# A change to a kernel

A Trainium2 kernel in raw Bass. Each change is traced through the code before it is run; then its result is given, and at the end why.

## The inputs

From the reference program:

~~~python
kernel_name = 'mk_gps_d4_gnn_r32_3acf6d'
~~~

The reference program's inputs, by name, type and shape:

~~~text
x: float32 [3125, 256]
src: int32 [50000]
dst: int32 [50000]
edge_weight: float32 [50000]
node_vec: float32 [3125]
L0_gnn_weight: float32 [256, 256]
L0_gnn_bias: float32 [256]
L0_mix_Wq: float32 [256, 256]
L0_mix_bq: float32 [256]
L0_mix_Wk: float32 [256, 256]
L0_mix_bk: float32 [256]
L0_mix_Wv: float32 [256, 256]
L0_mix_bv: float32 [256]
L0_mix_Wo: float32 [256, 256]
L0_mix_bo: float32 [256]
L0_mix_W1: float32 [256, 1024]
L0_mix_b1: float32 [1024]
L0_mix_W2: float32 [1024, 256]
L0_mix_b2: float32 [256]
L0_mix_ln1_g: float32 [256]
L0_mix_ln1_b: float32 [256]
L0_mix_ln2_g: float32 [256]
L0_mix_ln2_b: float32 [256]
L0_ffn_Wr: float32 [256, 8]
L0_ffn_br: float32 [8]
L0_ffn_W1: float32 [8, 256, 256]
L0_ffn_b1: float32 [8, 256]
L0_ffn_g1: float32 [8, 256]
L0_ffn_be1: float32 [8, 256]
L0_ffn_m1: float32 [8, 256]
L0_ffn_v1: float32 [8, 256]
L0_ffn_W2: float32 [8, 256, 256]
L0_ffn_b2: float32 [8, 256]
L0_ffn_g2: float32 [8, 256]
L0_ffn_be2: float32 [8, 256]
L0_ffn_m2: float32 [8, 256]
L0_ffn_v2: float32 [8, 256]
L0_ffn_Wo: float32 [8, 256, 256]
L0_ffn_bo: float32 [8, 256]
L1_gnn_W1: float32 [512, 256]
L1_gnn_a_src1: float32 [1, 4, 128]
L1_gnn_a_dst1: float32 [1, 4, 128]
L1_gnn_b1: float32 [512]
L1_gnn_W2: float32 [256, 512]
L1_gnn_a_src2: float32 [1, 1, 256]
L1_gnn_a_dst2: float32 [1, 1, 256]
L1_gnn_b2: float32 [256]
L1_mix_kln_weight: float32 [8, 1, 32]
L1_mix_kln_bias: float32 [8, 1, 32]
L1_mix_vln_weight: float32 [8, 1, 32]
L1_mix_vln_bias: float32 [8, 1, 32]
L1_ffn_Wr: float32 [256, 8]
L1_ffn_W1s: float32 [256, 1024]
L1_ffn_b1s: float32 [1024]
L1_ffn_W2s: float32 [1024, 256]
L1_ffn_b2s: float32 [256]
L1_ffn_W1p: float32 [8, 256, 1024]
L1_ffn_b1p: float32 [8, 1024]
L1_ffn_W2p: float32 [8, 1024, 256]
L1_ffn_b2p: float32 [8, 256]
L2_gnn_W1: float32 [256, 256]
L2_gnn_a_src1: float32 [4, 64]
L2_gnn_a_dst1: float32 [4, 64]
L2_gnn_b1: float32 [256]
L2_gnn_W2: float32 [256, 256]
L2_gnn_a_src2: float32 [1, 256]
L2_gnn_a_dst2: float32 [1, 256]
L2_gnn_b2: float32 [256]
L2_mix_t: float32 [4]
L2_mix_w_qkv: float32 [256, 384]
L2_mix_mem_kv: float32 [2, 4, 32, 4]
L2_mix_w_out: float32 [128, 256]
L2_mix_b_out: float32 [256]
L2_mix_g_out: float32 [256]
L2_mix_g_pre: float32 [256]
L2_ffn_attention_mask: float32 [8, 1, 1, 128]
L2_ffn_wr: float32 [256, 1]
L2_ffn_br: float32 [1]
L2_ffn_w1: float32 [256, 1024]
L2_ffn_b1: float32 [1024]
L2_ffn_w2: float32 [1024, 256]
L2_ffn_b2: float32 [256]
L3_gnn_gat_w: float32 [256, 256]
L3_gnn_gat_a_src: float32 [4, 64]
L3_gnn_gat_a_tgt: float32 [4, 64]
L3_gnn_gat_b: float32 [256]
L3_gnn_ln_local_g: float32 [256]
L3_gnn_ln_local_b: float32 [256]
L3_gnn_ln_global_g: float32 [256]
L3_gnn_ln_global_b: float32 [256]
L3_gnn_ln2_g: float32 [256]
L3_gnn_ln2_b: float32 [256]
L3_gnn_in_proj_w: float32 [512, 256]
L3_gnn_conv_w: float32 [256, 4]
L3_gnn_conv_b: float32 [256]
L3_gnn_x_proj_w: float32 [48, 256]
L3_gnn_dt_proj_w: float32 [256, 16]
L3_gnn_dt_proj_b: float32 [256]
L3_gnn_A_log: float32 [256, 16]
L3_gnn_D_param: float32 [256]
L3_gnn_out_proj_w: float32 [256, 256]
L3_gnn_wl: float32 [256, 256]
L3_gnn_wg: float32 [256, 256]
L3_gnn_ff1_w: float32 [512, 256]
L3_gnn_ff1_b: float32 [512]
L3_gnn_ff2_w: float32 [256, 512]
L3_gnn_ff2_b: float32 [256]
L3_mix_Wq: float32 [256, 256]
L3_mix_Wk: float32 [256, 256]
L3_mix_Wv: float32 [256, 256]
L3_mix_Wm: float32 [256, 256]
L3_mix_W1: float32 [512, 512]
L3_mix_W2: float32 [512, 256]
L3_mix_g1: float32 [256]
L3_mix_b1: float32 [256]
L3_mix_g2: float32 [256]
L3_mix_b2: float32 [256]
L3_ffn_gate_w: float32 [256, 8]
L3_ffn_gate_b: float32 [8]
L3_ffn_w1: float32 [8, 256, 1024]
L3_ffn_b1: float32 [8, 1024]
L3_ffn_w2: float32 [8, 1024, 256]
L3_ffn_b2: float32 [8, 256]
~~~

## The kernel

This version passes the check below. Parts that the changes do not touch are left out, as marked.

~~~python
from contextlib import ExitStack
import concourse.bass as bass
from concourse import mybir
from concourse.alu_op_type import AluOpType as ALU
F32 = mybir.dt.float32
BF16 = mybir.dt.bfloat16
I32 = mybir.dt.int32
ACT = mybir.ActivationFunctionType
AX = mybir.AxisListType
ts = bass.ts
N = 3125
E = 50000
# ... lines 13 to 24 left out
HB, TB = 3, 4
NG = -(-((E + T * (EB * 128 - 1)) // (EB * 128)) // 8) * 8
ET = NG * EB
# ... lines 28 to 71 left out
def norm_cols(nc, G, src, dst, gain=None, shift=None, add=None, unbounded=False):
    C = dst if add is None else src
    by_pool = () if gain is not None and add is None else (1, 4) if gain is None else (0, 1, 2, 3)
    with Stage(nc) as s:
# ... lines 76 to 86 left out
        def times_root(eng, i, to):
            return eng.tensor_tensor(to[:, :, ts(i, CW)], C[:, :, ts(i, CW)],
# ... lines 89 to 268 left out
def rms_cols(nc, G, src, dst, gain, add=None):
    with Stage(nc) as s:
# ... lines 271 to 276 left out
        with nc.Block() as block:
# ... lines 278 to 306 left out
            def _(v):
                c = Chain(v, steps)
                for i in range(NCH):
# ... lines 310 to 313 left out
                    to = dst if add is None else tmp
# ... lines 315 to 323 left out
def dense_cols(nc, G, src, kc, w, mo, out, bias=None, func=ACT.Identity, add=None, kp=128, mp=128):
    NB = min(mo, 4)
    with Stage(nc) as s:
        W = s.sb("W", [kp, kc, mo * mp])
        B = bias if bias is not None else s.sb("B", [mp, mo])
        loaded, mm_done, out_done, zeroed = [s.sem(x) for x in ("loaded", "mm", "out", "zeroed")]
        with nc.Block() as block:
# ... lines 331 to 334 left out
            def _(pe):
                pe.wait_ge(loaded, 16)
                for i in range(NCH):
                    for m in range(mo):
                        pe.wait_ge(out_done, i * mo + m + 1)
                        for k in range(kc):
                            mm = pe.matmul(G.PS[0:mp, m % NB, 0:CW], W[:, k, ts(m, mp)], src[:, k, ts(i, CW)],
                                           start=(k == 0), stop=(k == kc - 1))
                        mm.then_inc(mm_done, 1)
            def evacuate(eng, one):
                eng.sem_inc(out_done, NB)
# ... lines 346 to 352 left out
            if add is not None:
                @block.vector
                def _(v):
                    evacuate(v, lambda i, m: v.scalar_tensor_tensor(
                        out=out[:, m, ts(i, CW)], in0=G.PS[0:mp, m % NB, 0:CW], scalar=B[:, m:m + 1],
                        in1=add[:, m, ts(i, CW)], op0=ALU.add, op1=ALU.add))
            else:
                @block.scalar
                def _(act):
                    evacuate(act, lambda i, m: act.activation(
                        out[:, m, ts(i, CW)], G.PS[0:mp, m % NB, 0:CW], func, bias=B[:, m:m + 1]))
def project_rows(nc, G, src, kc, parts, M, dst, bias=(), kp=128, mul=None, store=None, norm_of=None):
    with Stage(nc) as s:
        W = s.sb("W", [kp, kc, M])
        B = s.sb("B", [P, M]) if bias else None
# ... lines 368 to 370 left out
        with nc.Block() as block:
# ... lines 372 to 407 left out
            def _(v):
# ... lines 409 to 412 left out
                for i in range(T // U):
                    for u in range(U):
                        t = i * U + u
                        v.wait_ge(mm_done, U + t + 1)
                        to = dst[:, ts(t, 1), :].rearrange("p a m -> p (a m)")
                        if bias:
                            ins = v.tensor_tensor(to, G.PS[0:P, u, 0:M], B[:, :], ALU.add)
                        elif mul is not None:
                            ins = v.tensor_scalar(to, G.PS[0:P, u, 0:M], mul[:, ts(t, 1)], None, ALU.mult)
                        else:
                            ins = v.tensor_copy(to, G.PS[0:P, u, 0:M])
                        ins.then_inc(out_done, 1)
def rows_to_cols(nc, G, rows, M, dst, add=False):
# ... lines 426 to 537 left out
def ffn(nc, G, src, kc, w1, b1, w2, b2, F, func, out, base=None, chunks=range(NCH), weights=None, load=True, beside=Idle(), late=False):
    MH = F // 128
    with Stage(nc) as s:
# ... lines 541 to 543 left out
        Y = s.sb("Y", [128, KD, CW])
        up_done, h_done, down_done, y_done, out_done = [s.sem(x) for x in ("up", "h", "down", "y", "out")]
        with nc.Block() as block:
# ... lines 547 to 599 left out
            def _(v):
# ... lines 601 to 603 left out
                for i, c in enumerate(chunks):
                    if not late:
                        v.wait_ge(down_done, 4 + (i + 1) * MH)
                        for o in range(KD):
                            to = Y[:, o, :] if base is not False else out[:, o, ts(c, CW)]
                            ins = v.tensor_scalar(to, G.PS[:, 4 + o, 0:CW], b2[:, o:o + 1], None, ALU.add)
# ... lines 610 to 654 left out
def finish(nc, G, src, out):
    with Stage(nc) as s:
        rows = s.sb("rows", [P, T, D])
        by_row = src[:, :, 0:N].rearrange("p m (q t) -> p m q t", t=T)
        stored, turned, out_done = [s.sem(x) for x in ("stored", "turned", "out")]
        def store(eng, j):
            for i in range(j, T // U, 2):
                eng.wait_ge(out_done, (i + 1) * U)
                eng.dma_start(out.rearrange("(p t) d -> p t d", t=T)[:, i * U:(i + 1) * U, :],
                              rows[:, i * U:(i + 1) * U, :]).then_inc(stored, 16)
        with nc.Block() as block:
            @block.sync
            def _(sp):
                store(sp, 0)
                sp.wait_ge(stored, 16 * (T // U))
            @block.scalar
            def _(act):
                store(act, 1)
                act.wait_ge(stored, 16 * (T // U))
            @block.tensor
            def _(pe):
                for t in range(T):
                    if t >= 6:
                        pe.wait_ge(out_done, t - 5)
                    for m in range(KD):
                        mm = pe.transpose(G.PS[0:P, t % 6, ts(m, 128)], by_row[:, m, :, t], G.ident[:, :])
                    mm.then_inc(turned, 1)
            @block.vector
            def _(v):
                for t in range(T):
                    v.wait_ge(turned, t + 1)
                    v.tensor_copy(rows[:, t, :], G.PS[0:P, t % 6, 0:D]).then_inc(out_done, 1)
# ... lines 687 to 876 left out
def experts_ffn(nc, G, w1, b1, w2, b2, F, func, n, S, NT, tile_expert):
    MH, RB = F // 128, S // 128
    with Stage(nc) as s:
# ... lines 880 to 882 left out
        H, Y = s.sb("H", [128, MH, S]), [s.sb(f"Y{j}", [128, RB, D]) for j in range(2)]
# ... lines 884 to 1016 left out
def bn_ffn(nc, G, I, out, n_exp=8):
    names = ["W1", "W2", "Wo"]
    w = [I["L0_ffn_" + x] for x in names]
    with Stage(nc) as s:
# ... lines 1021 to 1027 left out
        Y = s.sb("Y", [128, KD, CW])
# ... lines 1029 to 1127 left out
class Ranking(Idle):
# ... lines 1129 to 1160 left out
    def vector_first(self, v):
# ... lines 1162 to 1164 left out
        self.finish(v)
# ... lines 1166 to 1169 left out
    def finish(self, v):
        c, part = self.c, self.part
        c(v.tensor_tensor(part[:, 0:2, :], part[:, 0:2, :], part[:, 2:4, :], ALU.add))
        c(v.tensor_tensor(self.dst[:, :], part[:, 0, :], part[:, 1, :], ALU.add))
# ... lines 1174 to 1203 left out
def top_k_ffn(nc, G, I):
    kept = N // 2 - 1
    with Stage(nc) as s:
# ... lines 1207 to 1211 left out
        Y = s.sb("Y", [128, KD, NC])
# ... lines 1213 to 1221 left out
def elu_like(nc, x, n, plus_one, add=None):
# ... lines 1223 to 1343 left out
def key_value_sums(nc, G, wk, wv, bk, bv, kv, ksum):
    V0, RS = D, 4
    with Stage(nc) as s:
        W = s.sb("W", [128, KD, 2 * D])
        B = s.sb("B", [P, 2 * D]) if bk is not None else None
# ... lines 1349 to 1356 left out
        with nc.Block() as block:
# ... lines 1358 to 1393 left out
            def _(v):
# ... lines 1395 to 1409 left out
                def finish(t):
                    r = R[t % RS]
                    v.wait_ge(exp_done, t + 1)
                    v.wait_ge(moved, t + 1)
                    v.scalar_tensor_tensor(out=r[:, 0:D], in0=r[:, 0:D], scalar=0.0, in1=low[t % RS][:, :],
                                           op0=ALU.max, op1=ALU.add).then_inc(key_done, 1)
# ... lines 1416 to 1418 left out
                for t in range(T):
                    evacuate(t)
                    if t >= 1:
                        finish(t - 1)
                finish(T - 1)
# ... lines 1424 to 1486 left out
        attend_cols(nc, G, G.xn, kv, None, o, add=G.xn)
        add_cols(nc, flat3(G.xT), flat3(o))
def mix2(nc, G, I):
    p = lambda n: I["L2_mix_" + n]
    HID = 128
    with Stage(nc) as s:
# ... lines 1493 to 1496 left out
        with Stage(nc) as s2:
            R = s2.sb("R", [P, T, 3 * HID])
            sums = s2.sb("sums", [128, 1, 128])
# ... lines 1500 to 1551 left out
            outer_sums(nc, G, R[:, :, HID:2 * HID], R[:, :, 2 * HID:3 * HID], ctxm, sums, kb=1,
                       extra=(mem[:, 0, :], mem[:, 1, :]))
            def divide(c, v):
                c(v.tensor_reduce(part[:, :], sums[:, 0, :], AX.X, ALU.max))
# ... lines 1556 to 1916 left out
def edge_views(nc, G):
    MAGIC = 12582912.0
    with Stage(nc) as s:
# ... lines 1920 to 1930 left out
        with nc.Block() as block:
            @block.vector
            def _(v):
# ... lines 1934 to 1960 left out
                for to, at in ((G.in_first, 0), (G.in_last, 127)):
                    c(v.tensor_tensor(eq[:, :, :], dstT[:, :, :], dstT[:, :, at:at + 1].to_broadcast([TT, CT, 128]), ALU.is_equal))
                    c(v.tensor_scalar(to[:, :, :], eq[:, :, :], -1.0, -NEG, ALU.add, ALU.mult))
# ... lines 1964 to 2015 left out
def edge_weights(nc, G, AL, H, TW, loops, everywhere, sums, spare=None):
# ... lines 2017 to 2019 left out
    with Stage(nc) as s:
# ... lines 2021 to 2028 left out
        Z, B = [s.sb(x, [TT, CT, H, 128]) for x in ("Z", "B")]
# ... lines 2030 to 2045 left out
        with nc.Block() as block:
            @block.gpsimd
            def _(pool):
# ... lines 2049 to 2058 left out
                if sums:
                    for g in range(sums.slots):
                        if g >= 2:
                            sums.landed(pool, g - 2)
                        sums.gather(pool, g)
# ... lines 2064 to 2245 left out
class EdgeSums:
    def __init__(self, G, s, table, W, H, TW, acc, slots, room=None, bank=0, banks=None, split=None):
# ... lines 2248 to 2259 left out
        self.hot = [s.sb(f"hot{j}", [128, TB, P]) for j in range(HB)]
# ... lines 2261 to 2279 left out
    def one_hots(self, v, b):
        if b >= HB:
            v.wait_ge(self.summed, (b - HB + 1) * TB)
        v.tensor_tensor(self.hot[b % HB][:, :, :], self.G.iota[:, :].unsqueeze(1).to_broadcast([128, TB, P]),
                        self.G.edges[:, b * TB:(b + 1) * TB, 2:3].bitcast(F32).to_broadcast([128, TB, P]),
                        ALU.is_equal).then_inc(self.hot_done, 1)
    def scale(self, v, b):
        if not self.H:
            return
        g, n = b * TB, self.split
        u = g % self.slots
        if g >= self.slots:
            v.wait_ge(self.summed, g + TB - self.slots)
        v.tensor_copy(self.R[:, u:u + TB, self.W:self.WH], self.TW[:, g:g + TB, :]).then_inc(self.tails, 1)
        if n:
            for j in range(TB):
                self.landed(v, g + j)
            r = self.R[:, u:u + TB, 0:n * self.C].rearrange("p t (h c) -> p t h c", h=n)
            v.tensor_tensor(r, r, self.TW[:, g:g + TB, 0:n].unsqueeze(3).to_broadcast([128, TB, n, self.C]), ALU.mult).then_inc(self.low, 1)
    def targets(self, nc, b):
        _, blocks_of = nc.values_load_multi_w_load_instructions(
            self.G.bucket[0:1, ts(b, TB)], engines=[mybir.EngineType.DVE], min_val=0, max_val=T - 1,
            skip_runtime_bounds_check_because="a count of at most T - 1 comparisons that hold")
        return blocks_of
    def add(self, v, g, b):
        k = g % self.banks
        v.wait_ge(self.summed, g + 1)
        if g:
            v.wait_ge(self.put, g)
        to = self.acc[:, ts(b, 1), 0:self.WH].rearrange("p a w -> p (a w)")
        if self.wide:
            to = to.rearrange("p (a w) -> p a w", a=2)
            v.tensor_tensor(to, to, self.G.PS[0:P, 2 * k:2 * k + 2, 0:self.WH // 2], ALU.add).then_inc(self.put, 1)
        else:
            v.tensor_tensor(to, to, self.G.PS[0:P, self.bank + k, 0:self.WH], ALU.add).then_inc(self.put, 1)
    def tensor(self, pe, g):
        u, k, half, b = g % self.slots, g % self.banks, self.WH // 2, g // TB
        hot = self.hot[b % HB][:, g % TB, :]
        if g % TB == 0:
# ... lines 2319 to 2331 left out
def aggregate(nc, G, sums, early=0, own=None, ranking=None):
    NB = ET // TB
    with Stage(nc) as s:
        own_here = s.sem("own")
        with nc.Block() as block:
            @block.sync
            def _(sp):
                if ranking:
                    ranking.sync(sp)
                if own is not None:
                    sp.dma_start(own[:, :, :], sums.table.rearrange("(t p) d -> p t d", p=P)).then_inc(own_here, 16)
                    sp.wait_ge(own_here, 16)
            @block.gpsimd
            def _(pool):
                for g in range(early, ET):
                    sums.gather(pool, g)
            @block.scalar
            def _(act):
                for g in range(ET):
                    sums.scalar(act, g)
            @block.vector
            def _(v):
                if ranking:
                    ranking.start(v)
                sums.one_hots(v, 0)
                sums.one_hots(v, 1)
                to = sums.targets(nc, 0)
                sums.scale(v, 0)
                for b in range(NB):
                    if b + 2 < NB:
                        sums.one_hots(v, b + 2)
                    if b + 1 < NB:
                        to_next = sums.targets(nc, b + 1)
                        sums.scale(v, b + 1)
                    for j in range(TB):
                        sums.add(v, b * TB + j, to[j])
                    to = to_next
                    if ranking and b >= 8 and b % 3 == 0 and (b - 8) // 3 < T:
                        ranking.step(v, (b - 8) // 3)
                if ranking:
                    ranking.finish(v)
            @block.tensor
            def _(pe):
                if ranking:
                    ranking.tensor(pe)
                for g in range(ET):
                    sums.tensor(pe, g)
def table_rows(nc, G, src, kc, w, W, table, wa=None, H=0, AL=None, mul=None, acc=None, park=(), norm_of=None):
    pair = W + 2 * H > 512
    NB = 4 if pair else 6
    with Stage(nc) as s:
        Wt = s.sb("Wt", [128, kc, W + 2 * H])
        B = [s.sb(f"B{j}", [P, U, W]) for j in range(2)]
        loaded, mm_done, out_done, scores = [s.sem(x) for x in ("loaded", "mm", "out", "scores")]
        stored = [s.sem(f"stored{j}") for j in range(2)]
        parked = s.sem("parked")
# ... lines 2388 to 2394 left out
        with nc.Block() as block:
            @block.sync
            def _(sp):
# ... lines 2398 to 2402 left out
                for to, of in park:
                    sp.dma_start(to, of).then_inc(parked, 16)
# ... lines 2405 to 2420 left out
            def _(pe):
# ... lines 2422 to 2425 left out
                for t in range(T):
                    b = t % NB
                    if norm and (t == 0 or last_piece(t) > last_piece(t - 1)):
                        norm.ready(pe, last_piece(t))
                    if t >= NB:
                        pe.wait_ge(out_done, t - NB + 1)
                        if H:
                            pe.wait_ge(scores, t - NB + 1)
# ... lines 2434 to 2442 left out
            def _(v):
                if norm:
                    norm.vector(v)
                for t in range(T):
                    b, i = t % NB, t // U
                    to = B[i % 2][:, t % U, :]
# ... lines 2449 to 2455 left out
                    if mul is not None:
                        v.tensor_scalar(to, ps, mul[:, t:t + 1], None, ALU.mult).then_inc(out_done, 1)
                    else:
                        v.tensor_copy(to, ps).then_inc(out_done, 1)
def gat(nc, G, layer, src, kc, w, W, H, bias, acc, slots, loops=False, eps=0.0, everywhere=False, room=None, spare=None, norm_of=None):
    C, HT = W // H, H * (1 + loops)
    table = G.table[0:N * W].rearrange("(n w) -> n w", w=W)
    with Stage(nc) as s:
        AL, TW = s.sb("AL", [P, T, 2 * H]), s.sb("TW", [128, ET, HT])
# ... lines 2465 to 2467 left out
        sums = early or EdgeSums(G, s, table, W, H, TW, acc, slots)
# ... lines 2469 to 2471 left out
        aggregate(nc, G, sums, slots if early else 0, own)
# ... lines 2473 to 2522 left out
def gnn0(nc, G, I):
    table = G.table[0:N * D].rearrange("(n w) -> n w", w=D)
    with Stage(nc) as s:
# ... lines 2526 to 2530 left out
        ranking, sums = Ranking(G, s, key, place), EdgeSums(G, s, table, D, 0, None, acc, 24)
# ... lines 2532 to 2544 left out
        aggregate(nc, G, sums, ranking=ranking)
# ... lines 2546 to 2557 left out
        rows_to_cols(nc, G, acc, D, G.xT, add=True)
def far_to_cols(nc, G, far, M, dst):
    mo = M // 128
    with Stage(nc) as s:
# ... lines 2562 to 2564 left out
        to = dst[:, :, 0:N].rearrange("p m (q t) -> p m q t", t=T)
# ... lines 2566 to 2569 left out
        with nc.Block() as block:
# ... lines 2571 to 2587 left out
            def _(v):
                v.memset(dst[:, :, N:NC], 0.0)
                for t in range(T):
                    v.wait_ge(turned, t + 1)
                    v.tensor_copy(to[:, :, :, t],
# ... lines 2593 to 2755 left out
def state_scan(nc, G, xc, dt, X, z, A_log, Dp, S, y, acc, make_sums):
    UN = S * KD
    with Stage(nc) as s:
# ... lines 2759 to 2767 left out
        sums, acc_clear, NB = make_sums(s), s.sem("acc_clear"), ET // TB
        with nc.Block() as block:
            @block.gpsimd
            def _(pool):
                pool.memset(acc[:, :, :], 0.0).then_inc(acc_clear, 1)
                for g in range(ET):
                    sums.gather(pool, g)
# ... lines 2775 to 2778 left out
            def _(act):
# ... lines 2780 to 2785 left out
                for m in range(NCH * S):
                    i, t = divmod(m, S)
                    for k in range(KD):
                        n = m * KD + k
                        if n == 0:
                            act.wait_ge(a_done, 2)
                        if n >= 4:
                            act.wait_ge(h_done, n - 3)
                        act.activation(dA[n % 4][:, :], dt[:, k, ts(i, CW)], ACT.Exp, scale=A[:, k, t:t + 1]).then_inc(dA_done, 1)
                    for g in range(m * TB, m * TB + TB) if m < NB else []:
                        sums.scalar(act, g)
                    if m:
                        keep(m - 1)
                keep(NCH * S - 1)
            @block.tensor
            def _(pe):
                def add_up(m):
                    i, t = divmod(m, S)
                    pe.wait_ge(hc_done, m + 1)
                    if t == 0 and i:
                        pe.wait_ge(out_done, i)
                    for k in range(KD):
                        mm = pe.matmul(PS[:, 4 + k, 0:CW], G.ident[:, :], hc[m % 2][:, k, :], start=(t == 0), stop=(t == S - 1))
                    mm.then_inc(summed, 1)
                for m in range(NCH * S):
                    i, t = divmod(m, S)
                    if m >= 2:
                        pe.wait_ge(hc_done, m - 1)
                    for j in range(2):
                        mm = pe.matmul(PS[:, 2 * (m % 2) + j, 0:CW], G.ident[:, 32 * (j + 1) + t:32 * (j + 1) + t + 1].to_broadcast([128, 128]), X[:, ts(i, CW)], start=True, stop=True)
                    mm.then_inc(spread, 1)
                    if m >= 2:
                        add_up(m - 2)
                    for g in range((m - 1) * TB, m * TB) if 1 <= m <= NB else []:
                        sums.tensor(pe, g)
                add_up(NCH * S - 2)
                add_up(NCH * S - 1)
            @block.vector
            def _(v):
                v.wait_ge(a_done, 1)
                v.tensor_scalar(A[:, :, :], A[:, :, :], -1.0, None, ALU.mult).then_inc(a_done, 1)
                v.memset(last[:, :, :], 0.0).then_inc(cleared, 1)
                v.wait_ge(cleared, 1)
                def drive(m):
                    i, t = divmod(m, S)
                    if t == 0:
                        if i:
                            v.wait_ge(dB_done, m)
                        v.tensor_tensor(u[:, :, :], dt[:, :, ts(i, CW)], xc[:, :, ts(i, CW)], ALU.mult).then_inc(u_done, 1)
                        v.wait_ge(u_done, i + 1)
                    v.wait_ge(spread, m + 1)
                    if m >= 2:
                        v.wait_ge(h_done, (m - 1) * KD)
                    v.tensor_tensor(dB[m % 2][:, :, :], u[:, :, :], PS[:, 2 * (m % 2):2 * (m % 2) + 1, 0:CW].to_broadcast([128, KD, CW]),
                                    ALU.mult).then_inc(dB_done, 1)
                def read_out(m):
                    v.wait_ge(h_done, (m + 1) * KD)
                    if m >= 2:
                        v.wait_ge(summed, m - 1)
                    v.tensor_tensor(hc[m % 2][:, :, :], h[m % 2][:, :, :],
                                    PS[:, 2 * (m % 2) + 1:2 * (m % 2) + 2, 0:CW].to_broadcast([128, KD, CW]), ALU.mult).then_inc(hc_done, 1)
                def finish(i):
                    v.wait_ge(summed, (i + 1) * S)
                    for k in range(KD):
                        v.scalar_tensor_tensor(out=y[:, k, ts(i, CW)], in0=xc[:, k, ts(i, CW)], scalar=Dp[:, k:k + 1],
                                               in1=PS[:, 4 + k, 0:CW], op0=ALU.mult, op1=ALU.add).then_inc(y_steps, 1)
                    v.wait_ge(y_steps, (i + 1) * KD)
                    v.tensor_tensor(y[:, :, ts(i, CW)], y[:, :, ts(i, CW)], z[:, :, ts(i, CW)], ALU.mult).then_inc(out_done, 1)
                drive(0)
                v.wait_ge(acc_clear, 1)
                sums.one_hots(v, 0)
                sums.one_hots(v, 1)
                to = sums.targets(nc, 0)
                sums.scale(v, 0)
                for m in range(NCH * S):
                    i, t = divmod(m, S)
                    v.wait_ge(dB_done, m + 1)
                    if m >= 2:
                        v.wait_ge(hc_done, m - 1)
                        v.wait_ge(last_done, m - 1)
                    if i:
                        v.wait_ge(last_done, m - S + 1)
                    for k in range(KD):
# ... lines 2869 to 2881 stand in the diff
                    if m + 1 < NB:
# ... lines 2883 to 2889 stand in the diff
def settle(nc, G, acc, W, H, bias, eps):
    C = W // H
    with Stage(nc) as s:
        M, Bw = s.sb("M", [P, T, H]), s.sb("Bw", [P, W])
        steps, loaded = s.sem("steps"), s.sem("loaded")
        with nc.Block() as block:
            @block.sync
            def _(sp):
                sp.dma_start(Bw[:, :], over(bias, P)).then_inc(loaded, 16)
            @block.vector
            def _(v):
                c = Chain(v, steps)
                c(v.tensor_scalar(M[:, :, :], acc[:, :, W:W + H], eps, None, ALU.add))
                c(v.reciprocal(M[:, :, :], M[:, :, :]))
                for h in range(H):
                    r = acc[:, :, h * C:(h + 1) * C]
                    c(v.tensor_tensor(r, r, M[:, :, h:h + 1].to_broadcast([P, T, C]), ALU.mult))
                v.wait_ge(loaded, 16)
                c(v.tensor_tensor(acc[:, :, 0:W], acc[:, :, 0:W], Bw[:, :].unsqueeze(1).to_broadcast([P, T, W]), ALU.add))
def gnn3(nc, G, I):
    p = lambda n: I["L3_gnn_" + n]
    S, R = 16, 16
    far = G.far[0:N * D].rearrange("(n w) -> n w", w=D)
    table = G.table[0:N * D].rearrange("(n w) -> n w", w=D)
    both = G.xx[:, :, :].rearrange("p a b -> p (a b)")
    H, W = 4, D
    acc = both[0:P, 0:T * (W + H)].rearrange("p (t w) -> p t w", t=T)
    room = both[:, T * (W + H):]
    with Stage(nc) as s:
        place_i = G.place
        restored = s.sem("restored")
        AL, TW = s.sb("AL", [P, T, 2 * H]), s.sb("TW", [128, ET, H])
        table_rows(nc, G, G.xn, KD, p("gat_w_T"), W, table, G.wa[4], H, AL, park=((G.kept[0], flat3(G.xT)), (G.kept[1], flat3(G.xn))), norm_of=G.xT)
        edge_weights(nc, G, AL, H, TW, False, True, None)
        def beside(stage):
            return EdgeSums(G, stage, table, W, H, TW, acc, 20, room, bank=6, banks=2, split=1)
        with Stage(nc) as s2:
            xc, z = s2.sb("xc", [128, KD, NC]), s2.sb("z", [128, KD, NC])
            with Stage(nc) as s3:
                xp = s3.sb("xp", [128, KD, NC])
                spread_tokens(nc, G, place_i[:, :].unsqueeze(2), 1, far)
                far_to_cols(nc, G, far, D, xp)
                raw = s3.sb("raw", [128, KD, NC])
                w = p("in_proj_w_T")
                dense_cols(nc, G, xp, KD, w[:, 0:D], KD, raw)
                dense_cols(nc, G, xp, KD, w[:, D:2 * D], KD, z)
                act_cols(nc, z[:, :, :], ACT.Silu)
                conv(nc, G, raw, p("conv_w"), G.vec("L3_gnn_conv_b"), xc)
            dt = s2.sb("dt", [128, KD, NC])
            w = p("x_proj_w_T")
            X = s2.sb("X", [128, NC])
            step_projections(nc, G, xc, w, p("dt_proj_w_T"), G.vec("L3_gnn_dt_proj_b"), X, dt)
            softplus_cols(nc, G, dt)
            state_scan(nc, G, xc, dt, X, z, p("A_log"), G.vec("L3_gnn_D_param"), S, xc, acc, beside)
            settle(nc, G, acc, W, H, p("gat_b"), 1e-16)
            local = dt
            rows_to_cols(nc, G, acc[:, :, 0:D], D, local)
            with nc.Block() as block:
                @block.sync
                def _(sp):
                    sp.dma_start(G.kept[2], flat3(local)).then_inc(restored, 16)
                    sp.dma_start(flat3(G.xn), G.kept[1]).then_inc(restored, 16)
                    sp.dma_start(flat3(G.xT), G.kept[0]).then_inc(restored, 16)
            dense_cols(nc, G, xc, KD, p("out_proj_w_T"), KD, z)
            finish(nc, G, z, far)
            with Stage(nc) as s3:
                s3.sem("all_back")
                with nc.Block() as block:
                    @block.sync
                    def _(sp):
                        sp.wait_ge(restored, 48)
        hl, ha, g = [s.sb(x, [128, KD, NC]) for x in ("hl", "ha", "g")]
        local_back = s.sem("local_back")
        with nc.Block() as block:
            @block.sync
            def _(sp):
                sp.dma_start(flat3(hl), G.kept[2]).then_inc(local_back, 16)
        gather_to_cols(nc, G, far, place_i, G.xn, ha)
        norm_cols(nc, G, ha, ha, gain=G.vec("L3_gnn_ln_global_g"), shift=G.vec("L3_gnn_ln_global_b"), unbounded=True)
        with Stage(nc) as s2:
# ... lines 2970 to 2988 left out
def build(nc, I, out):
    class G:
        pass
    with ExitStack() as mem:
        mem.enter_context(nc.allow_non_contiguous_dma(reason="biases, a feature to a partition"))
# ... lines 2994 to 2997 left out
        G.blockmask, G.before, G.upto = sb("blockmask", [128, 128]), sb("before", [P, P]), sb("upto", [P, P])
        G.after = sb("after", [128, 128])
# ... lines 3000 to 3059 left out
        finish(nc, G, G.xT, out)
# ... lines 3061 to 3077 left out
~~~

## The check

Each version is built for the chip and then run in the instruction-level simulator with its race detector on. The run must end, and the outputs must be finite and agree with the reference within bounds. A version can fail by a data race, a semaphore race, a deadlock, NaN or inf, wrong values, a read of memory that it has not written, or a refusal by the build. The simulator fills memory that was never written with NaN and refuses most reads of bytes that still belong to an earlier tile.

## Change 1, to the kernel above

~~~diff
--- before.py
+++ after.py
@@ -2869,13 +2869,14 @@
                         v.wait_ge(dA_done, m * KD + k + 1)
                         v.tensor_tensor_scan(h[m % 2][:, k, :], dA[(m * KD + k) % 4][:, :], dB[m % 2][:, k, :], last[:, k, t:t + 1],
                                              ALU.mult, ALU.add).then_inc(h_done, 1)
+                        if m < NB:
+                            sums.add(v, m * TB + k, to[k])
                     if t == 1 and i:
                         finish(i - 1)
-                    if m < NB:
-                        sums.add(v, m * TB, to[0])
-                        sums.add(v, m * TB + 1, to[1])
                     if m + 1 < NCH * S:
                         drive(m + 1)
+                    if m < NB:
+                        sums.add(v, m * TB + 2, to[2])
                     read_out(m)
                     if m + 2 < NB:
                         sums.one_hots(v, m + 2)
@@ -2883,7 +2884,6 @@
                         to_next = sums.targets(nc, m + 1)
                         sums.scale(v, m + 1)
                     if m < NB:
-                        sums.add(v, m * TB + 2, to[2])
                         sums.add(v, m * TB + 3, to[3])
                     to = to_next
                 finish(NCH - 1)
~~~

### Trace

1. Hunk one, inside `for k in range(KD)`: `if m < NB: sums.add(v, m * TB + k, to[k])` is added after each scan. It touches `acc`, PSUM banks 6 and 7, `sums.summed` and `put`. The two adds for `to[0]` and `to[1]`, which stood after `finish(i - 1)`, are removed. The `to[2]` add is placed between `drive(m + 1)` and `read_out(m)`. Hunk two removes the `to[2]` add from after `scale`; `to[3]` stays there.

2. Sizes. The scan uses banks 0 to 3 for `spread` and `4 + k` for sums, while `EdgeSums` is made with `bank=6, banks=2`; so KD = 2 and k is 0 or 1. `gnn3` sets S = 16. TB = 4. E = 50000 at 128 edges a tile needs at least 391 tiles, so NB is at least 98. The condition `m < NB` therefore holds at m = 17.

3. Does each add still occur once and in order? For m = 0: g = 0 after the first scan, 1 after the second, 2 after `drive(1)`, 3 after `scale`. `add` waits `self.put >= g`, and the order 0, 1, 2, 3 satisfies it. `to` still holds block m's registers, since `to = to_next` comes last. `to[0]` to `to[3]` keep their indices.

4. First trip. `sums.add(v, 0, ...)` waits `summed >= 1`. PE reaches `sums.tensor(pe, 0)` in its trip 1, after `spread` for m = 1. There is no `add_up` in that trip and no `hc_done` wait. ACT issues `sums.scalar` for 0 to 3 in its trip 0, after two exps that need no `h_done`. The trip can proceed on the printed lines. The inner lines of `tensor` are left out.

5. Middle trip, m = 8. `add(32)` needs PE trip 9. That trip waits `hc_done >= 8`, met by `read_out(7)`. `add_up(7)` has t = 7, so there is no `out_done` wait. ACT's `scalar` 32 follows exps n = 16 and 17, which need `h_done >= 14`; vector trip 7 left it at 16. The adds between the scans thus do not hold up ACT here. `drive(9)` waits `spread >= 10`, sent at the head of PE trip 9, before its tensors.

6. The removed adds stood after `if t == 1 and i: finish(i - 1)`; the new ones stand before it. Does the add depend on that `finish`? Take m = 17: i = 1, t = 1. The vector engine runs scan k = 0, then `sums.add(v, 68, to[0])`, which executes `v.wait_ge(self.summed, 69)`. `finish(0)` is behind it in the same queue.

7. Who raises `sums.summed` to 69? `sums.tensor(pe, 68)`, issued from `range((m - 1) * TB, m * TB)`, which is 68 to 71 only in PE trip 18. Earlier in that trip stands `add_up(16)`. For 16, `divmod(16, 16)` gives i = 1, t = 0, so `if t == 0 and i: pe.wait_ge(out_done, i)` waits for `out_done >= 1`.

8. Who raises `out_done`? The last instruction of `finish`, `.then_inc(out_done, 1)`; the first is `finish(0)`, printed at vector trip 17 after the k loop. So vector waits for PE's tensor 68, PE waits for `out_done` 1, and `out_done` 1 is behind vector's wait. Could PE pass its wait to run tensor 68 early? The Trainium skill allows TensorE to pull weight loads ahead, but matmuls start and complete in program order, and a semaphore wait in the instruction stream stands before them. The cycle is closed.

9. Did the old order have this cycle? At trip 17 it ran `finish(0)` first. That needs the local `summed >= 16`, from `add_up(15)` in PE trip 17, whose tensors 64 to 67 were consumed in vector trip 16. `out_done` became 1 and then `add(68)` followed. Only the move creates the loop.

10. The moved `to[2]` add. `add(m*4 + 2)` needs a tensor in PE trip m + 1, which precedes PE trip m + 2, the one that needs `read_out(m)`. No cycle arises from it. Memory: `acc` and banks 6 and 7 remain guarded by `summed` and `put`; no new operand appears.

11. Weighing: earlier trips show no race or stale read on the printed lines, and the cycle at m = 17 occurs on every schedule. The forecast is that the vector and tensor engines wait on each other for ever in `state_scan`.

Verdict before the run: it deadlocks (chance of passing: 3 in 100).

### Result

The version deadlocked.

~~~text
DeadlockException: Deadlock detected!
simulate(): machine quiescent with 25 timeline(s) still parked — deadlock:
  core 0 I-87024: parked on SemWait { wait: SyncWait { sync_type: semaphore, id: 134, ant_name: Some("edge_summed_98"), wait_mode: sem_ge_imm, wait_value: Some(69), wait_reg: None }, receive_overhead_ns: 8 }
  core 0 I-88753: parked on SemWait { wait: SyncWait { sync_type: semaphore, id: 107, ant_name: Some("h_98"), wait_mode: sem_ge_imm, wait_value: Some(36), wait_reg: None }, receive_overhead_ns: 8 }
[cut]
~~~

## Trying a fix

Steps 6 to 8 found this. `edge_summed_98` awaiting 69 is the count that the vector's `sums.add(v, 68, to[0])` waits for; `h_98` awaiting 36 is scan 35's increment, stranded behind that wait, likely for ACT's `keep(17)`. The rest is cut. `finish(i - 1)` must precede the first add; hoisting it keeps the interleaving.

~~~diff
--- before.py
+++ after.py
@@ -2866,4 +2866,6 @@
                     if i:
                         v.wait_ge(last_done, m - S + 1)
+                    if t == 1 and i:
+                        finish(i - 1)
                     for k in range(KD):
                         v.wait_ge(dA_done, m * KD + k + 1)
@@ -2872,6 +2874,4 @@
                         if m < NB:
                             sums.add(v, m * TB + k, to[k])
-                    if t == 1 and i:
-                        finish(i - 1)
                     if m + 1 < NCH * S:
                         drive(m + 1)
~~~

At trip 17 `finish(0)` needs `summed` 16 from `add_up(15)`, which precedes the tensors 64 to 67 already consumed in trip 16. It then raises `out_done` to 1, freeing `add_up(16)` and tensor 68. Increment counts and space are unchanged. `finish` writes only the previous chunk of `y`, whose `xc` columns `drive` has already read. The remaining risk lies in the left-out waits of `tensor`, `scalar` and `keep`; passing is likely. Chance of passing: 92 in 100.

The patched version passed the check.

The run confirms that hoisting `finish(i - 1)` above the k loop removes the deadlock; the patched version was not run on a chip. The patch cures the fault and keeps all the moved adds. It orders more than the cycle needs: in trips with t = 1 and i above 0, both scans now stand behind `finish`, although the first scan could precede it. Naming `keep(17)` remains a guess at left-out lines. The message names no engine, so giving the line that awaits 69 to the vector engine would be an inference too: the count fits the printed wait of `sums.add(v, 68, to[0])`, but a left-out wait, such as one in the Pool's `gather`, could await the same count. Either way `summed` stopped short of 69; the wait of PE for `out_done` is not among the printed lines.

## Why change 1 failed

The deciding rule comes from the code: each engine's block runs in order, so a wait may not stand ahead of an increment on which its own producer depends. Before the change, `finish(i - 1)` stood ahead of that trip's adds, so `out_done` rose first. A chip would hang too (not run): the Trainium skill's page on debugging hangs lists an unsatisfiable set of semaphore waits as a cause.

The trace in hindsight. Steps 6 to 8 decided it and hold. Step 9's contrast with the old order agrees with the patched version, which again runs `finish` ahead of the trip's adds. Steps 4, 7 and 10 rest partly on the body of `tensor`, of which all but the first lines are left out. The pass bears out step 10 in the simulator: the moved `to[2]` add stays in the patched version.

To carry over. When a blocking consumer is moved earlier on one engine, list every signal that now comes after it and check whether the producer it waits for needs one of them, directly or through another engine. Do this at the trip where a guard such as `t == 1 and i` first holds, not only at the first trips.
